# A change to a kernel

A Trainium2 kernel in Tile. Each change is traced through the code before it is run; then its result is given, and at the end why.

## The inputs

From the reference program:

~~~python
kernel_name = 'mk_flamingo_gated_d1_seqx_r4_244abd'
def setup_inputs(seed: int=0):
    np.random.seed(seed)
    _w = jnp.asarray
    def _rec_inputs():
        import jax
        import jax.numpy as jnp
        _rk = jax.random.key(seed)
        x = -0.000125 + 0.9999 * jax.random.normal(jax.random.fold_in(_rk, 1), (4, 512, 512), jnp.float32)
        _lenS = 512 - jax.random.randint(jax.random.fold_in(_rk, 7), (4,), 0, max(1, 512 // 4) + 1, jnp.int32)
        _lenS2 = 512 - jax.random.randint(jax.random.fold_in(_rk, 8), (4,), 0, max(1, 512 // 4) + 1, jnp.int32)
        itok_BxS_13_99985 = jax.random.randint(jax.random.fold_in(_rk, 11), (4, 512), 13, 99986, jnp.int32)
        _ctx_2048P = jax.random.normal(jax.random.fold_in(_rk, 12), (4, 16, 512), jnp.float32)
        _ctx_2048c = jax.random.dirichlet(jax.random.fold_in(_rk, 512), 0.3 * jnp.ones((16,), jnp.float32), (4, 512))
        _ctx_2048t = jnp.einsum('bsk,bkd->bsd', _ctx_2048c, _ctx_2048P)
        _ctx_2048t = _ctx_2048t * jax.lax.rsqrt(jnp.mean(jnp.square(_ctx_2048t)) + 1e-12) * 0.953939
        ctx_2048 = 6.82029e-06 + 0.0200006 * (_ctx_2048t + 0.3 * jax.random.normal(jax.random.fold_in(_rk, 612), (4, 512, 512), jnp.float32))
        _g = jax.random.normal(jax.random.fold_in(_rk, 9001), (2, 1), jnp.float32)
        _g = jnp.sign(_g) * jnp.maximum(jnp.abs(_g), 1.0) + (_g == 0) * 1.0
        g_xattn = _g[0]
        g_ffn = _g[1]
        return (x, itok_BxS_13_99985, ctx_2048, g_xattn, g_ffn)
    x, itok_BxS_13_99985, ctx_2048, g_xattn, g_ffn = _rec_inputs()
    def _L0_xattn_setup():
        import jax, jax.numpy as jnp
        import numpy as np
        B, S, D = (4, 1024, 512)
        E = 4
        F = 2048 // E
        VOCAB = 25000
        key = jax.random.key(seed)
        k1, k2, k3, k4, k5 = jax.random.split(key, 5)
        hidden_states = jax.random.normal(k1, (B, S, D), dtype=jnp.float32)
        token_ids = jax.random.randint(k2, (B, S), 0, VOCAB, dtype=jnp.int64)
        Wg = jax.random.normal(k3, (E, F, D), dtype=jnp.float32) * 0.02
        Wu = jax.random.normal(k4, (E, F, D), dtype=jnp.float32) * 0.02
        Wd = jax.random.normal(k5, (E, D, F), dtype=jnp.float32) * 0.02
        return {'hidden_states': hidden_states, 'token_ids': token_ids, 'Wg': Wg, 'Wu': Wu, 'Wd': Wd}
    _L0_xattn_all = _L0_xattn_setup()
    _L0_xattn_in = {k: v for k, v in _L0_xattn_all.items() if k in ()}
    del _L0_xattn_all
    def _L0_ffn_setup():
        import jax, jax.numpy as jnp
        import numpy as np
        TOP_K = 2
        key = jax.random.key(seed)
        ks = jax.random.split(key, 5)
        B, S, D, INTER, E = (4, 512, 512, 512, 8)
        x = jax.random.normal(ks[0], (B, S, D), dtype=jnp.float32)
        w1 = jax.random.normal(ks[1], (INTER, D), dtype=jnp.float32) * (1.0 / np.sqrt(D))
        w3 = jax.random.normal(ks[2], (INTER, INTER), dtype=jnp.float32) * (1.0 / np.sqrt(INTER))
        w2 = jax.random.normal(ks[3], (D, INTER), dtype=jnp.float32) * (1.0 / np.sqrt(INTER))
        wr = jax.random.normal(ks[4], (E, D), dtype=jnp.float32) * (1.0 / np.sqrt(D))
        return {'x': x, 'w1': w1, 'w3': w3, 'w2': w2, 'wr': wr}
    _L0_ffn_all = _L0_ffn_setup()
    _L0_ffn_in = {k: v for k, v in _L0_ffn_all.items() if k in ('w1', 'w3', 'w2', 'wr')}
    del _L0_ffn_all
    return {'x': x, 'itok_BxS_13_99985': itok_BxS_13_99985, 'ctx_2048': ctx_2048, 'g_xattn': g_xattn, 'g_ffn': g_ffn, 'L0_ffn_w1': _L0_ffn_in['w1'], 'L0_ffn_w3': _L0_ffn_in['w3'], 'L0_ffn_w2': _L0_ffn_in['w2'], 'L0_ffn_wr': _L0_ffn_in['wr']}
~~~

## The kernel

This version passes the check below.

~~~python
from contextlib import ExitStack
import concourse.bass as bass
import concourse.tile as tile
from concourse import mybir
from concourse.masks import make_identity
from concourse._compat import with_exitstack
F32 = mybir.dt.float32
I32 = mybir.dt.int32
AF = mybir.ActivationFunctionType
ALU = mybir.AluOpType
AX = mybir.AxisListType
P = 128
EPS = 1e-5
BOUNDS = (6250.0, 12500.0, 18750.0)
@with_exitstack
def tile_gated_moe_ffn(
    ctx: ExitStack,
    tc: tile.TileContext,
    x: bass.AP,
    ids: bass.AP,
    ctxT: bass.AP,
    g_xattn: bass.AP,
    g_ffn: bass.AP,
    w1T: bass.AP,
    w3T: bass.AP,
    w2T: bass.AP,
    wrT: bass.AP,
    out: bass.AP,
):
    nc = tc.nc
    NT, D = x.shape
    E = ctxT.shape[0] // D
    NR = wrT.shape[1]
    KC = D // P
    TB = 512
    NB = NT // TB
    TT = TB // P
    const = ctx.enter_context(tc.tile_pool(name="const", bufs=1))
    big = ctx.enter_context(tc.tile_pool(name="big", bufs=1))
    xp = ctx.enter_context(tc.tile_pool(name="xp", bufs=10))
    work = ctx.enter_context(tc.tile_pool(name="work", bufs=4))
    maskp = ctx.enter_context(tc.tile_pool(name="maskp", bufs=2))
    small = ctx.enter_context(tc.tile_pool(name="small", bufs=4))
    ps_mm = ctx.enter_context(tc.tile_pool(name="ps_mm", bufs=4, space=bass.MemoryType.PSUM))
    ps_tp = ctx.enter_context(tc.tile_pool(name="ps_tp", bufs=3, space=bass.MemoryType.PSUM))
    ps_acc = ctx.enter_context(tc.tile_pool(name="ps_acc", bufs=1, space=bass.MemoryType.PSUM))
    xs, idt = {}, {}
    def load_block(b):
        ib = maskp.tile([P, TB], I32, tag="ids", bufs=1, name=f"ids_{b}")
        nc.gpsimd.dma_start(ib, ids[0:1, b * TB : (b + 1) * TB].to_broadcast([P, TB]))
        idt[b] = ib
        for t in range(TT):
            xt = xp.tile([P, D], F32, tag="x", name=f"x_{b}_{t}")
            r0 = b * TB + t * P
            nc.sync.dma_start(xt, x[r0 : r0 + P, :])
            xs[b, t] = xt
    load_block(0)
    gates = const.tile([P, 2], F32, tag="gates", name="gates")
    nc.gpsimd.dma_start(gates[:, 0:1], g_xattn.to_broadcast([P, 1]))
    nc.gpsimd.dma_start(gates[:, 1:2], g_ffn.to_broadcast([P, 1]))
    cts = []
    for e in range(E):
        ct = const.tile([P, KC, D], F32, tag=f"ct{e}", name=f"ct{e}")
        nc.sync.dma_start(ct, ctxT[e * D : (e + 1) * D, :].rearrange("(k p) f -> p k f", p=P))
        cts.append(ct)
    def load_w(src, name):
        w = const.tile([P, KC, src.shape[1]], F32, tag=name, name=name)
        nc.gpsimd.dma_start(w, src.rearrange("(k p) f -> p k f", p=P))
        return w
    ident = const.tile([P, P], F32, tag="ident", name="ident")
    make_identity(nc, ident)
    rank = const.tile([P, TT, NR], F32, tag="rank", name="rank")
    for e in range(NR):
        nc.vector.memset(rank[:, :, e : e + 1], float(NR - e))
    tg = const.tile([P, 2], F32, tag="tg", name="tg")
    nc.scalar.activation(tg, gates, AF.Tanh)
    wr = load_w(wrT, "wr")
    w1 = load_w(w1T, "w1")
    w3 = load_w(w3T, "w3")
    w2 = load_w(w2T, "w2")
    x_first = const.tile([NR, D], F32, tag="x_first", name="x_first")
    acc = ps_acc.tile([NR, D], F32, tag="acc", name="acc")
    def layernorm(tiles, name):
        mv = small.tile([P, TT, 2], F32, tag="mv", name=f"mv_{name}")
        for t, xt in enumerate(tiles):
            st = small.tile([P, 6], F32, tag="st", name=f"st_{name}_{t}")
            nc.vector.bn_stats(st, xt)
            nc.vector.bn_aggr(mv[:, t, :], st)
        v = small.tile([P, TT], F32, tag="v", name=f"v_{name}")
        nc.vector.tensor_scalar_add(v, mv[:, :, 1], EPS)
        sd = small.tile([P, TT], F32, tag="sd", name=f"sd_{name}")
        nc.scalar.activation(sd, v, AF.Sqrt)
        r = small.tile([P, TT], F32, tag="r", name=f"r_{name}")
        nc.vector.reciprocal(r, sd)
        q = small.tile([P, TT], F32, tag="q", name=f"q_{name}")
        nc.vector.tensor_mul(q, r, r)
        nc.vector.tensor_mul(q, q, v)
        nc.vector.tensor_scalar(q, q, -0.5, 1.5, ALU.mult, ALU.add)
        rs = small.tile([P, TT], F32, tag="rs", name=f"rs_{name}")
        nc.vector.tensor_mul(rs, r, q)
        hs = []
        for t, xt in enumerate(tiles):
            h = work.tile([P, D], F32, tag="h", name=f"h_{name}_{t}")
            nc.vector.tensor_scalar(
                h, xt, mv[:, t, 0:1], rs[:, t : t + 1], ALU.subtract, ALU.mult
            )
            hs.append(h)
        return hs
    def transposed(hs, k, name):
        tp = ps_tp.tile([P, TB], F32, tag="tp", name=f"tp_{name}_{k}")
        for t, h in enumerate(hs):
            nc.tensor.transpose(
                tp[:, t * P : (t + 1) * P], h[:, k * P : (k + 1) * P], ident
            )
        return tp
    masks = {}
    def make_masks(b):
        ib = idt.pop(b)
        ms = [
            maskp.tile([P, TB], F32, tag=f"mask{e}", name=f"mask_{b}_{e}") for e in range(E)
        ]
        ge2 = work.tile([P, TB], F32, tag="tmp", name=f"ge2_{b}")
        nc.vector.tensor_single_scalar(ms[0], ib, BOUNDS[0], op=ALU.is_lt)
        nc.vector.tensor_single_scalar(ge2, ib, BOUNDS[1], op=ALU.is_ge)
        nc.vector.tensor_single_scalar(ms[3], ib, BOUNDS[2], op=ALU.is_ge)
        nc.vector.scalar_tensor_tensor(ms[1], ib, BOUNDS[0], ge2, ALU.is_ge, ALU.subtract)
        nc.vector.tensor_sub(ms[2], ge2, ms[3])
        masks[b] = ms
    def prepare(b):
        make_masks(b)
        hs = layernorm([xs[b, t] for t in range(TT)], f"a{b}")
        hm = big.tile([P, E, KC, TB], F32, tag="hm", name=f"hm_{b}")
        for k in range(KC):
            tp = transposed(hs, k, f"a{b}")
            for e in range(E):
                nc.vector.tensor_mul(hm[:, e, k, :], tp, masks[b][e])
        return hm
    def experts_up(b, hm):
        zs = [ps_mm.tile([P, TB], F32, tag="mm", name=f"z_{b}_{m}") for m in range(KC)]
        for e in range(E):
            for m in range(KC):
                for k in range(KC):
                    nc.tensor.matmul(
                        zs[m],
                        cts[e][:, k, m * P : (m + 1) * P],
                        hm[:, e, k, :],
                        start=(e == 0 and k == 0),
                        stop=(e == E - 1 and k == KC - 1),
                    )
        gm = big.tile([P, E, KC, TB], F32, tag="gm", name=f"gm_{b}")
        for m in range(KC):
            gu = work.tile([P, TB], F32, tag="tmp", name=f"gu_{b}_{m}")
            nc.scalar.activation(gu, zs[m], AF.Sigmoid)
            nc.vector.tensor_mul(gu, gu, zs[m])
            nc.vector.tensor_mul(gu, gu, zs[m])
            for e in range(E):
                nc.vector.tensor_mul(gm[:, e, m, :], gu, masks[b][e])
        masks.pop(b)
        return gm
    def experts_down(b, gm):
        for t in range(TT):
            y = ps_mm.tile([P, D], F32, tag="mm", name=f"y_{b}_{t}")
            for e in range(E):
                for m in range(KC):
                    nc.tensor.matmul(
                        y,
                        gm[:, e, m, t * P : (t + 1) * P],
                        cts[e][:, m, :],
                        start=(e == 0 and m == 0),
                        stop=(e == E - 1 and m == KC - 1),
                    )
            xt = xs[b, t]
            nc.vector.scalar_tensor_tensor(xt, y, tg[:, 0:1], xt, ALU.mult, ALU.add)
            r0 = b * TB + t * P
            skip = NR if r0 == 0 else 0
            if skip:
                nc.scalar.copy(x_first, xt[:NR, :])
            nc.sync.dma_start(out[r0 + skip : r0 + P, :], xt[skip:, :])
    def route(b, lg):
        def st(name, shape=(P, TT, NR)):
            return small.tile(list(shape), F32, tag=name, name=f"{name}_{b}")
        def wide(a):
            return a.unsqueeze(2).to_broadcast([P, TT, NR])
        def first_max(src, i):
            mx = st(f"mx{i}", (P, TT))
            nc.vector.tensor_reduce(mx, src, AX.X, ALU.max)
            oh = st(f"oh{i}")
            nc.vector.tensor_tensor(oh, src, wide(mx), ALU.is_equal)
            nc.vector.tensor_mul(oh, oh, rank)
            rk = st(f"rk{i}", (P, TT))
            nc.vector.tensor_reduce(rk, oh, AX.X, ALU.max)
            nc.vector.tensor_tensor(oh, oh, wide(rk), ALU.is_equal)
            return mx, oh
        l1 = st("l1")
        nc.vector.tensor_copy(l1, lg)
        m1, oh1 = first_max(l1, 1)
        l2 = st("l2")
        nc.vector.scalar_tensor_tensor(l2, oh1, -1e30, l1, ALU.mult, ALU.add)
        m2, oh2 = first_max(l2, 2)
        d = st("d", (P, TT))
        nc.vector.tensor_sub(d, m1, m2)
        p1 = st("p1", (P, TT))
        nc.scalar.activation(p1, d, AF.Sigmoid)
        p2 = st("p2", (P, TT))
        nc.scalar.activation(p2, d, AF.Sigmoid, scale=-1.0)
        g = st("g")
        nc.vector.tensor_tensor(g, oh1, wide(p1), ALU.mult)
        nc.vector.tensor_tensor(oh2, oh2, wide(p2), ALU.mult)
        nc.vector.tensor_add(g, g, oh2)
        return g
    def ffn_in(b):
        hs = layernorm([xs.pop((b, t)) for t in range(TT)], f"f{b}")
        hT = big.tile([P, KC, TB], F32, tag="hT", name=f"hT_{b}")
        for k in range(KC):
            nc.scalar.copy(hT[:, k, :], transposed(hs, k, f"f{b}"))
        lg = ps_tp.tile([P, TT, NR], F32, tag="tp", name=f"lg_{b}")
        for t in range(TT):
            for k in range(KC):
                nc.tensor.matmul(
                    lg[:, t, :],
                    hT[:, k, t * P : (t + 1) * P],
                    wr[:, k, :],
                    start=(k == 0),
                    stop=(k == KC - 1),
                )
        g = route(b, lg)
        s1 = big.tile([P, KC, TB], F32, tag="s1", name=f"s1_{b}")
        for m in range(KC):
            u = ps_mm.tile([P, TB], F32, tag="mm", name=f"u_{b}_{m}")
            for k in range(KC):
                nc.tensor.matmul(
                    u,
                    w1[:, k, m * P : (m + 1) * P],
                    hT[:, k, :],
                    start=(k == 0),
                    stop=(k == KC - 1),
                )
            sg = work.tile([P, TB], F32, tag="tmp", name=f"sg1_{b}_{m}")
            nc.scalar.activation(sg, u, AF.Sigmoid)
            nc.vector.tensor_mul(s1[:, m, :], sg, u)
        return g, s1
    def ffn_mid(b, g, s1):
        s2s = []
        for t in range(TT):
            u = ps_mm.tile([P, D], F32, tag="mm", name=f"v_{b}_{t}")
            for k in range(KC):
                nc.tensor.matmul(
                    u,
                    s1[:, k, t * P : (t + 1) * P],
                    w3[:, k, :],
                    start=(k == 0),
                    stop=(k == KC - 1),
                )
            s2 = work.tile([P, D], F32, tag="s2", name=f"s2_{b}_{t}")
            nc.scalar.activation(s2, u, AF.Sigmoid)
            nc.vector.tensor_mul(s2, s2, u)
            s2s.append(s2)
        for t, s2 in enumerate(s2s):
            nc.tensor.matmul(
                acc,
                g[:, t, :],
                s2,
                start=(b == 0 and t == 0),
                stop=(b == NB - 1 and t == TT - 1),
            )
    hm = prepare(0)
    mid = None
    for b in range(NB):
        if b + 1 < NB:
            load_block(b + 1)
        gm = experts_up(b, hm)
        if b:
            mid = ffn_in(b - 1)
        experts_down(b, gm)
        if b + 1 < NB:
            hm = prepare(b + 1)
        if b:
            ffn_mid(b - 1, *mid)
    mid = ffn_in(NB - 1)
    ffn_mid(NB - 1, *mid)
    a = work.tile([NR, D], F32, tag="tmp", name="a")
    nc.vector.tensor_copy(a, acc)
    aT = const.tile([P, KC, NR], F32, tag="aT", name="aT")
    tp = ps_tp.tile([P, KC, NR], F32, tag="tp", name="tp_a")
    for k in range(KC):
        nc.tensor.transpose(tp[:, k, :], a[:, k * P : (k + 1) * P], ident[:NR, :NR])
    nc.vector.tensor_copy(aT, tp)
    o = ps_mm.tile([NR, D], F32, tag="mm", name="o")
    for k in range(KC):
        nc.tensor.matmul(o, aT[:, k, :], w2[:, k, :], start=(k == 0), stop=(k == KC - 1))
    ob = work.tile([NR, D], F32, tag="tmp", name="ob")
    nc.vector.scalar_tensor_tensor(ob, o, tg[:NR, 1:2], x_first, ALU.mult, ALU.add)
    nc.sync.dma_start(out[0:NR, :], ob)
def kernel(
    x, itok_BxS_13_99985, ctx_2048, g_xattn, g_ffn, L0_ffn_w1, L0_ffn_w3, L0_ffn_w2, L0_ffn_wr
):
    import numpy as np
    import concourse.bacc as bacc
    from concourse.bass_utils import run_bass_kernel_spmd
    x = np.asarray(x)
    B, S, D = x.shape
    c = np.asarray(ctx_2048)
    given = {
        "x": x.reshape(B * S, D),
        "ids": np.asarray(itok_BxS_13_99985).reshape(1, B * S),
        "ctxT": c.transpose(0, 2, 1).reshape(-1, D),
        "g_xattn": np.asarray(g_xattn).reshape(1, 1),
        "g_ffn": np.asarray(g_ffn).reshape(1, 1),
        "w1T": np.asarray(L0_ffn_w1).T,
        "w3T": np.asarray(L0_ffn_w3).T,
        "w2T": np.asarray(L0_ffn_w2).T,
        "wrT": np.asarray(L0_ffn_wr).T,
    }
    nc = bacc.Bacc("TRN2", target_bir_lowering=False, num_devices=1)
    arrays, args = {}, []
    for name, a in given.items():
        a = np.ascontiguousarray(a)
        arrays[f"in_{name}_dram"] = a
        args.append(
            nc.dram_tensor(
                f"in_{name}_dram", a.shape, mybir.dt.from_np(a.dtype), kind="ExternalInput"
            ).ap()
        )
    args.append(nc.dram_tensor("out_0_dram", (B * S, D), F32, kind="ExternalOutput").ap())
    with tile.TileContext(nc) as tc:
        tile_gated_moe_ffn(tc, *args)
    r = run_bass_kernel_spmd(nc, [arrays], core_ids=[0])
    return np.asarray(r.results[0]["out_0_dram"]).reshape(B, S, D)
~~~

## The check

Each version is built for the chip and then run in the instruction-level simulator with its race detector on. The run must end, and the outputs must be finite and agree with the reference within bounds. A version can fail by a data race, a semaphore race, a deadlock, NaN or inf, wrong values, a read of memory that it has not written, or a refusal by the build. The simulator fills memory that was never written with NaN and refuses most reads of bytes that still belong to an earlier tile. Tile gives a tile its slot at its first write; tiles of one tag take their slots in the order in which the code first writes them, while other ready work may be reordered; a deadlock over slots is found when the kernel is built.

## Change 1, to the kernel above

~~~diff
--- before.py
+++ after.py
@@ -5,10 +5,13 @@
 from concourse.masks import make_identity
 from concourse._compat import with_exitstack
 F32 = mybir.dt.float32
+BF16 = mybir.dt.bfloat16
 I32 = mybir.dt.int32
 AF = mybir.ActivationFunctionType
 ALU = mybir.AluOpType
 AX = mybir.AxisListType
+PE = mybir.EngineType.PE
+ACT = mybir.EngineType.Activation
 P = 128
 EPS = 1e-5
 BOUNDS = (6250.0, 12500.0, 18750.0)
@@ -32,150 +35,270 @@
     E = ctxT.shape[0] // D
     NR = wrT.shape[1]
     KC = D // P
+    NJ = NT // P
+    NP = NJ + E - 1
     TB = 512
     NB = NT // TB
     TT = TB // P
     const = ctx.enter_context(tc.tile_pool(name="const", bufs=1))
-    big = ctx.enter_context(tc.tile_pool(name="big", bufs=1))
-    xp = ctx.enter_context(tc.tile_pool(name="xp", bufs=10))
-    work = ctx.enter_context(tc.tile_pool(name="work", bufs=4))
-    maskp = ctx.enter_context(tc.tile_pool(name="maskp", bufs=2))
+    xp = ctx.enter_context(tc.tile_pool(name="xp", bufs=5))
+    work = ctx.enter_context(tc.tile_pool(name="work", bufs=3))
+    s1p = ctx.enter_context(tc.tile_pool(name="s1p", bufs=2))
     small = ctx.enter_context(tc.tile_pool(name="small", bufs=4))
     ps_mm = ctx.enter_context(tc.tile_pool(name="ps_mm", bufs=4, space=bass.MemoryType.PSUM))
     ps_tp = ctx.enter_context(tc.tile_pool(name="ps_tp", bufs=3, space=bass.MemoryType.PSUM))
     ps_acc = ctx.enter_context(tc.tile_pool(name="ps_acc", bufs=1, space=bass.MemoryType.PSUM))
-    xs, idt = {}, {}
-    def load_block(b):
-        ib = maskp.tile([P, TB], I32, tag="ids", bufs=1, name=f"ids_{b}")
-        nc.gpsimd.dma_start(ib, ids[0:1, b * TB : (b + 1) * TB].to_broadcast([P, TB]))
-        idt[b] = ib
-        for t in range(TT):
-            xt = xp.tile([P, D], F32, tag="x", name=f"x_{b}_{t}")
-            r0 = b * TB + t * P
-            nc.sync.dma_start(xt, x[r0 : r0 + P, :])
-            xs[b, t] = xt
-    load_block(0)
-    gates = const.tile([P, 2], F32, tag="gates", name="gates")
-    nc.gpsimd.dma_start(gates[:, 0:1], g_xattn.to_broadcast([P, 1]))
-    nc.gpsimd.dma_start(gates[:, 1:2], g_ffn.to_broadcast([P, 1]))
-    cts = []
+    def ct_(shape, dtype, name):
+        return const.tile(list(shape), dtype, tag=name, name=name)
+    idt = ct_([P, NJ], I32, "idt")
+    nc.sync.dma_start(idt, ids)
+    gates = ct_([P, 2], F32, "gates")
+    nc.scalar.dma_start(gates[:, 0:1], g_xattn.to_broadcast([P, 1]))
+    nc.scalar.dma_start(gates[:, 1:2], g_ffn.to_broadcast([P, 1]))
+    cts = ct_([P, E * KC * D], F32, "cts")
     for e in range(E):
-        ct = const.tile([P, KC, D], F32, tag=f"ct{e}", name=f"ct{e}")
-        nc.sync.dma_start(ct, ctxT[e * D : (e + 1) * D, :].rearrange("(k p) f -> p k f", p=P))
-        cts.append(ct)
+        nc.sync.dma_start(
+            cts[:, e * KC * D : (e + 1) * KC * D].rearrange("p (k f) -> p k f", k=KC),
+            ctxT[e * D : (e + 1) * D, :].rearrange("(k p) f -> p k f", p=P),
+        )
     def load_w(src, name):
-        w = const.tile([P, KC, src.shape[1]], F32, tag=name, name=name)
-        nc.gpsimd.dma_start(w, src.rearrange("(k p) f -> p k f", p=P))
+        w = ct_([P, KC, src.shape[1]], F32, name)
+        nc.sync.dma_start(w, src.rearrange("(k p) f -> p k f", p=P))
         return w
-    ident = const.tile([P, P], F32, tag="ident", name="ident")
-    make_identity(nc, ident)
-    rank = const.tile([P, TT, NR], F32, tag="rank", name="rank")
-    for e in range(NR):
-        nc.vector.memset(rank[:, :, e : e + 1], float(NR - e))
-    tg = const.tile([P, 2], F32, tag="tg", name="tg")
-    nc.scalar.activation(tg, gates, AF.Tanh)
+    w1 = load_w(w1T, "w1")
     wr = load_w(wrT, "wr")
-    w1 = load_w(w1T, "w1")
     w3 = load_w(w3T, "w3")
     w2 = load_w(w2T, "w2")
-    x_first = const.tile([NR, D], F32, tag="x_first", name="x_first")
+    cum = ct_([P, E + 1, NJ], BF16, "cum")
+    nc.vector.memset(cum[:, 0, :], 1.0)
+    nc.vector.memset(cum[:, E, :], 0.0)
+    ones = ct_([P, P], BF16, "ones")
+    nc.vector.memset(ones, 1.0)
+    ones_f = ct_([P, E * NJ], F32, "ones_f")
+    nc.vector.memset(ones_f, 1.0)
+    ends = ct_([P, E + 1], F32, "ends")
+    nc.vector.memset(ends, 0.0)
+    tends = ct_([P, E + 1], F32, "tends")
+    nc.vector.memset(tends, 0.0)
+    before = ct_([P, P], BF16, "before")
+    nc.gpsimd.memset(before, -1.0)
+    nc.gpsimd.affine_select(
+        out=before, in_=before, pattern=[[-1, P]], compare_op=ALU.is_ge,
+        fill=0.0, base=0, channel_multiplier=1,
+    )
+    lane = ct_([P, P], BF16, "lane")
+    nc.gpsimd.iota(
+        lane, pattern=[[1, P]], base=0, channel_multiplier=0,
+        allow_small_or_imprecise_dtypes=True,
+    )
+    pass0 = ct_([P, NP + 1], F32, "pass0")
+    nc.gpsimd.iota(
+        pass0, pattern=[[P, NP + 1]], base=0, channel_multiplier=0,
+        allow_small_or_imprecise_dtypes=True,
+    )
+    row16 = ct_([P, 1], F32, "row16")
+    nc.gpsimd.iota(
+        row16, pattern=[[0, 1]], base=NJ, channel_multiplier=NJ,
+        allow_small_or_imprecise_dtypes=True,
+    )
+    jcol = ct_([P, NJ], BF16, "jcol")
+    nc.gpsimd.iota(
+        jcol, pattern=[[1, NJ]], base=0, channel_multiplier=0,
+        allow_small_or_imprecise_dtypes=True,
+    )
+    ident = ct_([P, P], F32, "ident")
+    make_identity(nc, ident)
+    rank = ct_([P, TT, NR], F32, "rank")
+    for e in range(NR):
+        nc.gpsimd.memset(rank[:, :, e : e + 1], float(NR - e))
+    tg = ct_([P, 2], F32, "tg")
+    nc.scalar.activation(tg, gates, AF.Tanh)
+    for e in range(1, E):
+        nc.vector.tensor_single_scalar(cum[:, e, :], idt, BOUNDS[e - 1], op=ALU.is_ge)
+    hot = ct_([P, E, NJ], BF16, "hot")
+    nc.vector.tensor_sub(hot, cum[:, 0:E, :], cum[:, 1 : E + 1, :])
+    cnt = ps_mm.tile([P, 2, E, NJ], F32, tag="mm", name="cnt")
+    nc.tensor.matmul(cnt[:, 0], ones, hot, start=True, stop=True)
+    nc.tensor.matmul(cnt[:, 1], before, hot, start=True, stop=True)
+    incl = ct_([P, E, NJ], F32, "incl")
+    nc.vector.tensor_tensor_scan(
+        incl.rearrange("p e j -> p (e j)"), ones_f, cnt[:, 0].rearrange("p e j -> p (e j)"),
+        0.0, ALU.mult, ALU.add,
+    )
+    nc.vector.tensor_copy(ends[:, 1 : E + 1], incl[:, :, NJ - 1])
+    num = ct_([P, E], I32, "num")
+    nc.vector.scalar_tensor_tensor(
+        num, ends[:, 1 : E + 1], float(P - 1), ends[:, 0:E], ALU.add, ALU.subtract
+    )
+    nc.vector.tensor_scalar(
+        num, num, 7, 7, ALU.logical_shift_right, ALU.logical_shift_left
+    )
+    nc.vector.tensor_tensor_scan(tends[:, 1 : E + 1], ones_f[:, 0:E], num, 0.0, ALU.mult, ALU.add)
+    shift = ct_([P, E], F32, "shift")
+    nc.vector.tensor_sub(shift, tends[:, 0:E], ends[:, 0:E])
+    place = ct_([P, E, NJ], F32, "place")
+    nc.vector.tensor_add(place, incl, cnt[:, 1])
+    nc.vector.tensor_tensor(
+        place, place, shift.unsqueeze(2).to_broadcast([P, E, NJ]), ALU.add
+    )
+    nc.vector.tensor_mul(place, place, hot)
+    padded = ct_([P, NJ], I32, "padded")
+    with nc.allow_low_precision("whole numbers below 4096"):
+        nc.vector.tensor_reduce(padded, place.rearrange("p e j -> p j e"), AX.X, ALU.add)
+    lanes_i = ct_([P, NJ], I32, "lanes_i")
+    nc.vector.tensor_single_scalar(lanes_i, padded, P - 1, op=ALU.bitwise_and)
+    lanes = ct_([P, NJ], F32, "lanes")
+    nc.vector.tensor_copy(lanes, lanes_i)
+    ge = ct_([P, NJ, NP + 1], BF16, "ge")
+    nc.vector.tensor_tensor(
+        ge,
+        padded.unsqueeze(2).to_broadcast([P, NJ, NP + 1]),
+        pass0.unsqueeze(1).to_broadcast([P, NJ, NP + 1]),
+        ALU.is_ge,
+    )
+    inpass = ct_([P, NJ, NP], BF16, "inpass")
+    nc.vector.tensor_sub(inpass, ge[:, :, 0:NP], ge[:, :, 1 : NP + 1])
+    what = ct_([P, NJ, 2, NP], BF16, "what")
+    nc.vector.tensor_scalar(what[:, :, 0, :], inpass, row16, None, ALU.mult)
+    nc.vector.tensor_tensor(
+        what[:, :, 1, :], inpass, jcol.unsqueeze(2).to_broadcast([P, NJ, NP]), ALU.mult
+    )
+    atlane = ct_([P, NJ, P], BF16, "atlane")
+    tok_ps = ps_mm.tile([P, 2, NP], F32, tag="mm", name="tok_ps")
+    for j in range(NJ):
+        nc.vector.tensor_scalar(atlane[:, j, :], lane, lanes[:, j : j + 1], None, ALU.is_equal)
+        nc.tensor.matmul(
+            tok_ps.rearrange("p c n -> p (c n)"),
+            atlane[:, j, :],
+            what[:, j].rearrange("p c n -> p (c n)"),
+            start=(j == 0),
+            stop=(j == NJ - 1),
+        )
+    tok = ct_([P, NP], F32, "tok")
+    nc.vector.tensor_reduce(tok, tok_ps.rearrange("p c n -> p n c"), AX.X, ALU.add)
+    from_row = ct_([P, NP], I32, "from_row")
+    nc.vector.tensor_scalar(from_row, tok, -float(NJ), 0.0, ALU.add, ALU.max)
+    later = ct_([P, E - 1, NP], F32, "later")
+    nc.vector.tensor_tensor(
+        later,
+        pass0[:, 0:NP].unsqueeze(1).to_broadcast([P, E - 1, NP]),
+        tends[:, 1:E].unsqueeze(2).to_broadcast([P, E - 1, NP]),
+        ALU.is_ge,
+    )
+    esum = ct_([P, NP], F32, "esum")
+    nc.vector.tensor_reduce(esum, later.rearrange("p e n -> p n e"), AX.X, ALU.add)
+    which = ct_([P, NP], I32, "which")
+    nc.vector.tensor_single_scalar(which, esum, float(KC * D), op=ALU.mult)
+    dshift = ct_([P, E - 1], F32, "dshift")
+    nc.vector.tensor_sub(dshift, shift[:, 1:E], shift[:, 0 : E - 1])
+    nc.vector.tensor_tensor(
+        later, later, dshift.unsqueeze(2).to_broadcast([P, E - 1, NP]), ALU.mult
+    )
+    ssum = ct_([P, NP], F32, "ssum")
+    nc.vector.tensor_reduce(ssum, later.rearrange("p e n -> p n e"), AX.X, ALU.add)
+    nc.vector.tensor_sub(ssum, pass0[:, 0:NP], ssum)
+    first = ct_([P, NP], I32, "first")
+    nc.vector.tensor_single_scalar(first, ssum, float(NT), op=ALU.min)
+    pad = ct_([P, NP], F32, "pad")
+    nc.vector.tensor_scalar(pad, tok, 1.0, float(4 * NT), ALU.is_lt, ALU.mult)
+    to_row = ct_([P, NP], I32, "to_row")
+    nc.vector.scalar_tensor_tensor(to_row, tok, -float(NJ), pad, ALU.add, ALU.add)
+    hT2 = ct_([P, KC, NT + P], F32, "hT2")
     acc = ps_acc.tile([NR, D], F32, tag="acc", name="acc")
-    def layernorm(tiles, name):
-        mv = small.tile([P, TT, 2], F32, tag="mv", name=f"mv_{name}")
-        for t, xt in enumerate(tiles):
-            st = small.tile([P, 6], F32, tag="st", name=f"st_{name}_{t}")
-            nc.vector.bn_stats(st, xt)
-            nc.vector.bn_aggr(mv[:, t, :], st)
-        v = small.tile([P, TT], F32, tag="v", name=f"v_{name}")
-        nc.vector.tensor_scalar_add(v, mv[:, :, 1], EPS)
-        sd = small.tile([P, TT], F32, tag="sd", name=f"sd_{name}")
-        nc.scalar.activation(sd, v, AF.Sqrt)
-        r = small.tile([P, TT], F32, tag="r", name=f"r_{name}")
-        nc.vector.reciprocal(r, sd)
-        q = small.tile([P, TT], F32, tag="q", name=f"q_{name}")
-        nc.vector.tensor_mul(q, r, r)
-        nc.vector.tensor_mul(q, q, v)
+    def layernorm(xt, name):
+        st = small.tile([P, 6], F32, tag="st", name=f"st_{name}")
+        nc.vector.bn_stats(st, xt)
+        mv = small.tile([P, 2], F32, tag="mv", name=f"mv_{name}")
+        nc.vector.bn_aggr(mv, st)
+        v = small.tile([P, 1], F32, tag="v", name=f"v_{name}")
+        nc.vector.tensor_scalar_add(v, mv[:, 1:2], EPS)
+        r = small.tile([P, 1], F32, tag="r", name=f"r_{name}")
+        nc.gpsimd.tensor_scalar(r, v, -0.5, None, ALU.pow)
+        q = small.tile([P, 1], F32, tag="q", name=f"q_{name}")
+        nc.vector.scalar_tensor_tensor(q, r, v, r, ALU.mult, ALU.mult)
         nc.vector.tensor_scalar(q, q, -0.5, 1.5, ALU.mult, ALU.add)
-        rs = small.tile([P, TT], F32, tag="rs", name=f"rs_{name}")
+        rs = small.tile([P, 1], F32, tag="rs", name=f"rs_{name}")
         nc.vector.tensor_mul(rs, r, q)
-        hs = []
-        for t, xt in enumerate(tiles):
-            h = work.tile([P, D], F32, tag="h", name=f"h_{name}_{t}")
-            nc.vector.tensor_scalar(
-                h, xt, mv[:, t, 0:1], rs[:, t : t + 1], ALU.subtract, ALU.mult
+        h = work.tile([P, D], F32, tag="h", name=f"h_{name}")
+        nc.vector.tensor_scalar(h, xt, mv[:, 0:1], rs, ALU.subtract, ALU.mult)
+        return h
+    def transposed(h, name):
+        tp = ps_tp.tile([P, KC * P], F32, tag="tp", name=f"tp_{name}")
+        for k in range(KC):
+            nc.tensor.transpose(tp[:, k * P : (k + 1) * P], h[:, k * P : (k + 1) * P], ident)
+        return tp
+    xs, hTs, gTs, gs, hs2, mats = {}, {}, {}, {}, {}, {}
+    def gather(p):
+        xt = xp.tile([P, D], F32, tag="x", name=f"x_{p}")
+        nc.gpsimd.indirect_dma_start(
+            out=xt,
+            out_offset=None,
+            in_=x,
+            in_offset=bass.IndirectOffsetOnAxis(ap=from_row[:, p : p + 1], axis=0),
+        )
+        xs[p] = xt
+    def prepare(p):
+        h = layernorm(xs[p], f"a{p}")
+        tp = transposed(h, f"a{p}")
+        hT = work.tile([P, KC * P], F32, tag="hT", name=f"hT_{p}")
+        nc.scalar.copy(hT, tp)
+        hTs[p] = hT
+    def up(p):
+        at = nc.values_load(
+            which[0:1, p : p + 1],
+            engines=[PE],
+            min_val=0,
+            max_val=(E - 1) * KC * D,
+            skip_runtime_bounds_check_because="a sum of E - 1 comparisons, times KC * D",
+        )
+        mats[p] = [cts[:, bass.ds(at + k * D, D)] for k in range(KC)]
+        z = ps_mm.tile([P, D], F32, tag="mm", name=f"z_{p}")
+        hT = hTs.pop(p)
+        for k in range(KC):
+            nc.tensor.matmul(
+                z, hT[:, k * P : (k + 1) * P], mats[p][k], start=(k == 0), stop=(k == KC - 1)
             )
-            hs.append(h)
-        return hs
-    def transposed(hs, k, name):
-        tp = ps_tp.tile([P, TB], F32, tag="tp", name=f"tp_{name}_{k}")
-        for t, h in enumerate(hs):
-            nc.tensor.transpose(
-                tp[:, t * P : (t + 1) * P], h[:, k * P : (k + 1) * P], ident
+        g = work.tile([P, D], F32, tag="g", name=f"g_{p}")
+        nc.scalar.activation(g, z, AF.Sigmoid)
+        nc.vector.tensor_mul(g, g, z)
+        nc.vector.tensor_mul(g, g, z)
+        gs[p] = g
+    def turn(p):
+        tp = transposed(gs.pop(p), f"g{p}")
+        gT = work.tile([P, KC * P], F32, tag="gT", name=f"gT_{p}")
+        nc.scalar.copy(gT, tp)
+        gTs[p] = gT
+    def down(p):
+        y = ps_mm.tile([P, D], F32, tag="mm", name=f"y_{p}")
+        gT = gTs.pop(p)
+        for k in range(KC):
+            nc.tensor.matmul(
+                y, gT[:, k * P : (k + 1) * P], mats[p][k], start=(k == 0), stop=(k == KC - 1)
             )
-        return tp
-    masks = {}
-    def make_masks(b):
-        ib = idt.pop(b)
-        ms = [
-            maskp.tile([P, TB], F32, tag=f"mask{e}", name=f"mask_{b}_{e}") for e in range(E)
-        ]
-        ge2 = work.tile([P, TB], F32, tag="tmp", name=f"ge2_{b}")
-        nc.vector.tensor_single_scalar(ms[0], ib, BOUNDS[0], op=ALU.is_lt)
-        nc.vector.tensor_single_scalar(ge2, ib, BOUNDS[1], op=ALU.is_ge)
-        nc.vector.tensor_single_scalar(ms[3], ib, BOUNDS[2], op=ALU.is_ge)
-        nc.vector.scalar_tensor_tensor(ms[1], ib, BOUNDS[0], ge2, ALU.is_ge, ALU.subtract)
-        nc.vector.tensor_sub(ms[2], ge2, ms[3])
-        masks[b] = ms
-    def prepare(b):
-        make_masks(b)
-        hs = layernorm([xs[b, t] for t in range(TT)], f"a{b}")
-        hm = big.tile([P, E, KC, TB], F32, tag="hm", name=f"hm_{b}")
-        for k in range(KC):
-            tp = transposed(hs, k, f"a{b}")
-            for e in range(E):
-                nc.vector.tensor_mul(hm[:, e, k, :], tp, masks[b][e])
-        return hm
-    def experts_up(b, hm):
-        zs = [ps_mm.tile([P, TB], F32, tag="mm", name=f"z_{b}_{m}") for m in range(KC)]
-        for e in range(E):
-            for m in range(KC):
-                for k in range(KC):
-                    nc.tensor.matmul(
-                        zs[m],
-                        cts[e][:, k, m * P : (m + 1) * P],
-                        hm[:, e, k, :],
-                        start=(e == 0 and k == 0),
-                        stop=(e == E - 1 and k == KC - 1),
-                    )
-        gm = big.tile([P, E, KC, TB], F32, tag="gm", name=f"gm_{b}")
-        for m in range(KC):
-            gu = work.tile([P, TB], F32, tag="tmp", name=f"gu_{b}_{m}")
-            nc.scalar.activation(gu, zs[m], AF.Sigmoid)
-            nc.vector.tensor_mul(gu, gu, zs[m])
-            nc.vector.tensor_mul(gu, gu, zs[m])
-            for e in range(E):
-                nc.vector.tensor_mul(gm[:, e, m, :], gu, masks[b][e])
-        masks.pop(b)
-        return gm
-    def experts_down(b, gm):
-        for t in range(TT):
-            y = ps_mm.tile([P, D], F32, tag="mm", name=f"y_{b}_{t}")
-            for e in range(E):
-                for m in range(KC):
-                    nc.tensor.matmul(
-                        y,
-                        gm[:, e, m, t * P : (t + 1) * P],
-                        cts[e][:, m, :],
-                        start=(e == 0 and m == 0),
-                        stop=(e == E - 1 and m == KC - 1),
-                    )
-            xt = xs[b, t]
-            nc.vector.scalar_tensor_tensor(xt, y, tg[:, 0:1], xt, ALU.mult, ALU.add)
-            r0 = b * TB + t * P
-            skip = NR if r0 == 0 else 0
-            if skip:
-                nc.scalar.copy(x_first, xt[:NR, :])
-            nc.sync.dma_start(out[r0 + skip : r0 + P, :], xt[skip:, :])
+        mats.pop(p)
+        xt = xs.pop(p)
+        nc.vector.scalar_tensor_tensor(xt, y, tg[:, 0:1], xt, ALU.mult, ALU.add)
+        nc.gpsimd.indirect_dma_start(
+            out=out,
+            out_offset=bass.IndirectOffsetOnAxis(ap=to_row[:, p : p + 1], axis=0),
+            in_=xt,
+            in_offset=None,
+            bounds_check=NT - 1,
+            oob_is_err=False,
+        )
+        hs2[p] = layernorm(xt, f"f{p}")
+    def place_out(p):
+        tp = transposed(hs2.pop(p), f"f{p}")
+        at = nc.values_load(
+            first[0:1, p : p + 1],
+            engines=[ACT],
+            min_val=max(0, p - (E - 1)) * P,
+            max_val=min(p * P, NT),
+            skip_runtime_bounds_check_because="P * pass less the pads before it, at most NT",
+        )
+        nc.scalar.copy(
+            hT2[:, :, bass.ds(at, P)], tp.rearrange("p (k t) -> p k t", k=KC)
+        )
     def route(b, lg):
         def st(name, shape=(P, TT, NR)):
             return small.tile(list(shape), F32, tag=name, name=f"{name}_{b}")
@@ -208,38 +331,35 @@
         nc.vector.tensor_tensor(oh2, oh2, wide(p2), ALU.mult)
         nc.vector.tensor_add(g, g, oh2)
         return g
-    def ffn_in(b):
-        hs = layernorm([xs.pop((b, t)) for t in range(TT)], f"f{b}")
-        hT = big.tile([P, KC, TB], F32, tag="hT", name=f"hT_{b}")
-        for k in range(KC):
-            nc.scalar.copy(hT[:, k, :], transposed(hs, k, f"f{b}"))
-        lg = ps_tp.tile([P, TT, NR], F32, tag="tp", name=f"lg_{b}")
-        for t in range(TT):
-            for k in range(KC):
-                nc.tensor.matmul(
-                    lg[:, t, :],
-                    hT[:, k, t * P : (t + 1) * P],
-                    wr[:, k, :],
-                    start=(k == 0),
-                    stop=(k == KC - 1),
-                )
-        g = route(b, lg)
-        s1 = big.tile([P, KC, TB], F32, tag="s1", name=f"s1_{b}")
+    def ffn(b):
+        c0 = b * TB
+        s1 = s1p.tile([P, KC, TB], F32, tag="s1", name=f"s1_{b}")
         for m in range(KC):
             u = ps_mm.tile([P, TB], F32, tag="mm", name=f"u_{b}_{m}")
             for k in range(KC):
                 nc.tensor.matmul(
                     u,
                     w1[:, k, m * P : (m + 1) * P],
-                    hT[:, k, :],
+                    hT2[:, k, c0 : c0 + TB],
                     start=(k == 0),
                     stop=(k == KC - 1),
                 )
-            sg = work.tile([P, TB], F32, tag="tmp", name=f"sg1_{b}_{m}")
+            sg = work.tile([P, TB], F32, tag="sg", name=f"sg1_{b}_{m}")
             nc.scalar.activation(sg, u, AF.Sigmoid)
             nc.vector.tensor_mul(s1[:, m, :], sg, u)
-        return g, s1
-    def ffn_mid(b, g, s1):
+            yield
+        lg = ps_tp.tile([P, TT, NR], F32, tag="tp", name=f"lg_{b}")
+        for t in range(TT):
+            for k in range(KC):
+                nc.tensor.matmul(
+                    lg[:, t, :],
+                    hT2[:, k, c0 + t * P : c0 + (t + 1) * P],
+                    wr[:, k, :],
+                    start=(k == 0),
+                    stop=(k == KC - 1),
+                )
+        g = route(b, lg)
+        yield
         s2s = []
         for t in range(TT):
             u = ps_mm.tile([P, D], F32, tag="mm", name=f"v_{b}_{t}")
@@ -251,10 +371,12 @@
                     start=(k == 0),
                     stop=(k == KC - 1),
                 )
-            s2 = work.tile([P, D], F32, tag="s2", name=f"s2_{b}_{t}")
+            s2 = work.tile([P, D], F32, tag="s2", bufs=5, name=f"s2_{b}_{t}")
             nc.scalar.activation(s2, u, AF.Sigmoid)
             nc.vector.tensor_mul(s2, s2, u)
             s2s.append(s2)
+            if t < TT - 1:
+                yield
         for t, s2 in enumerate(s2s):
             nc.tensor.matmul(
                 acc,
@@ -263,24 +385,43 @@
                 start=(b == 0 and t == 0),
                 stop=(b == NB - 1 and t == TT - 1),
             )
-    hm = prepare(0)
-    mid = None
-    for b in range(NB):
-        if b + 1 < NB:
-            load_block(b + 1)
-        gm = experts_up(b, hm)
-        if b:
-            mid = ffn_in(b - 1)
-        experts_down(b, gm)
-        if b + 1 < NB:
-            hm = prepare(b + 1)
-        if b:
-            ffn_mid(b - 1, *mid)
-    mid = ffn_in(NB - 1)
-    ffn_mid(NB - 1, *mid)
-    a = work.tile([NR, D], F32, tag="tmp", name="a")
+        yield
+    AHEAD = 3
+    for p in range(AHEAD):
+        gather(p)
+    prepare(0)
+    prepare(1)
+    waiting, running = [], []
+    for i in range(NP + 2):
+        if i < NP:
+            up(i)
+        if i >= 2:
+            place_out(i - 2)
+            q = i - 2
+            if q >= E + 2 and (q - E - 2) % TT == 0:
+                running.append(ffn((q - E - 2) // TT))
+        if running:
+            if next(running[0], 0) == 0:
+                running.pop(0)
+        if 1 <= i <= NP:
+            down(i - 1)
+        if i < NP:
+            turn(i)
+        if i + AHEAD < NP:
+            gather(i + AHEAD)
+        if running:
+            if next(running[0], 0) == 0:
+                running.pop(0)
+        if i + 2 < NP:
+            prepare(i + 2)
+    for r in running:
+        for _ in r:
+            pass
+    x_first = ct_([NR, D], F32, "x_first")
+    nc.sync.dma_start(x_first, out[0:NR, :])
+    a = work.tile([NR, D], F32, tag="a", name="a")
     nc.vector.tensor_copy(a, acc)
-    aT = const.tile([P, KC, NR], F32, tag="aT", name="aT")
+    aT = ct_([P, KC, NR], F32, "aT")
     tp = ps_tp.tile([P, KC, NR], F32, tag="tp", name="tp_a")
     for k in range(KC):
         nc.tensor.transpose(tp[:, k, :], a[:, k * P : (k + 1) * P], ident[:NR, :NR])
@@ -288,7 +429,7 @@
     o = ps_mm.tile([NR, D], F32, tag="mm", name="o")
     for k in range(KC):
         nc.tensor.matmul(o, aT[:, k, :], w2[:, k, :], start=(k == 0), stop=(k == KC - 1))
-    ob = work.tile([NR, D], F32, tag="tmp", name="ob")
+    ob = work.tile([NR, D], F32, tag="a", name="ob")
     nc.vector.scalar_tensor_tensor(ob, o, tg[:NR, 1:2], x_first, ALU.mult, ALU.add)
     nc.sync.dma_start(out[0:NR, :], ob)
 def kernel(
@@ -302,7 +443,7 @@
     c = np.asarray(ctx_2048)
     given = {
         "x": x.reshape(B * S, D),
-        "ids": np.asarray(itok_BxS_13_99985).reshape(1, B * S),
+        "ids": np.asarray(itok_BxS_13_99985).reshape(P, -1),
         "ctxT": c.transpose(0, 2, 1).reshape(-1, D),
         "g_xattn": np.asarray(g_xattn).reshape(1, 1),
         "g_ffn": np.asarray(g_ffn).reshape(1, 1),
~~~

### Trace

1. Diff in order.
 - Names: BF16, PE, ACT are added. NJ = 16, NP = 19, NT = 2048, E = 4, KC = 4, NR = 8.
 - Pools: `big` and `maskp` go; `xp` 5, `work` 3, `s1p` 2; PSUM stays 4 + 3 + 1 banks.
 - Loads: ids as [128,16], one `cts` of 8192 columns, weights on sync.
 - Index maths: `cum`, `hot`, `cnt`, `incl`, `ends`, `num`, `tends`, `shift`, `place`, `padded`, `lanes`, `ge`, `what`, `tok`, `from_row`, `which`, `first`, `to_row`.
 - Per pass: `gather`, `prepare`, `up`, `turn`, `down` (scatter to `out`), `place_out` into `hT2` at a register offset.
 - `ffn` becomes a generator reading `hT2`; `s2` gets 5 slots. The driver runs 21 trips.
 - Tail: `x_first` is read back from `out`. Host: ids reshaped to (128, 16).

2. Space. cts 32768, w1/w2/w3 24576, hT2 4·2176·4 = 34816, s1 16384, x 10240, work tags h, hT, g, gT, sg, a 6·3·2048 = 36864, s2 10240: 165888 bytes. atlane adds 4096, x_first 2048, and the rest is several KiB. This is far below about 208 KiB. PSUM is 8 banks; `cnt` takes 512 bytes and `tok_ps` 152, one bank each.

3. Ranks. `before` is -1 where p - f >= 0. So `cnt[:, 1]` at row f is minus the count of rows p >= f in column j. `incl` is the running total over (e, j), seeded 0. Their sum is the tokens ahead of (f, j): zero-based and sorted by expert. `ends[:, 1:5]` is filled from `incl[:, :, NJ - 1]`, while column 0 stays at the memset 0. `num` = (count + 127), shifted right and left by 7 as int32, gives a multiple of 128. `tends` is its scan, and `shift` the pads ahead of each expert. Each vector op has at most one PSUM input.

4. Is bf16 exact here? `row16` = 16(p+1), at most 2048, has an 8-bit significand p+1 <= 128, so it is exact. `jcol` <= 15 and `lane` <= 127 are exact. `hot` is 0 or 1, sums are in fp32. `place` is fp32 and `padded` int32, with the reduction wrapped in `allow_low_precision`.

5. Token lookup. `ge` compares with pass0 = 0, 128, ..., 2432; its difference marks one pass. Positions are at most 2048 + 4·127 = 2556 by a crude bound, but total passes are floor-limited: the sum of ceil(c/128) with sum c = 2048 is at most 16 + 3 = 19, so positions are < 2432. The matmul over p gives tok = 16(p+1) + j in one lane and pass. The row is tok - 16 = 16p + j, which matches `reshape(P, -1)`. An empty lane has tok 0: `from_row` = max(-16, 0) = 0, `to_row` = -16 + 8192 = 8176 > 2047, dropped by `bounds_check=NT - 1` with `oob_is_err=False`. Each real row is scattered once, so no duplicate destination index arises.

6. Matrix choice. `later` is 1 for each tends[1..3] <= 128p, the sum is 0..3, times 2048. Largest slice: 6144 + 1536 + 512 = 8192, the width of `cts`. In `up`, z[token, D] = hT.T @ cts_k equals the old product transposed; `down` uses the same slices, as the old code did.

7. `first`. `esum` is taken before `later` is multiplied in place. Telescoping `dshift` gives shift of the current expert, so first = 128p - pads. Pads are at most 381 < 384, so min_val (p-3)·128 holds. Trailing empty passes clamp to 2048 and write 2048..2175, inside NT + P.

8. Are the columns of a block ready? `ffn(0)` is appended after `place_out(6)`. Seven passes less three ended experts leave 896 - 381 = 515 >= 512 real columns. For b = 3, q = 18 is the last pass, i = 20. A middle case b = 1: q = 10, 1408 - 381 = 1027 >= 1024. Pad columns of pass q are overwritten by pass q+1 on ACT, and Tile emits the semaphores for these tile accesses. Later passes start above a block already handed over, so even an incomplete range estimate leaves no late overwrite of its bytes.

9. Do PE reads of `hT2` wait for the register-offset copies? The accesses are on a Tile tile, with min and max given to `values_load`; Tile emits the semaphores for tile accesses. How it bounds a dynamic slice is not printed.

10. Slots. x: at trip i, `gather(i+3)` takes the slot of x_{i-2}, whose `down` was in trip i-1; five slots suffice. h order is a0, a1, a2, f0, a3, f1, a4...: a4 at trip 2 needs f0's slot, read by `place_out(0)` earlier in trip 2. f1 needs a2's slot, already transposed. hT: hT_{i+2} needs hT_{i-1}, consumed by `up(i-1)`. gT lives one trip. s2: four live, five slots. ps_mm: z, u, y each get evacuated by instructions right behind them. No cycle appears.

11. Generator. It yields None, so `== 0` is true only at exhaustion; 9 yields plus the end take 10 steps, five trips per block against four between appends. The backlog is drained in order by the tail loop. `acc` has its own bank with start at b = 0, t = 0 and stop at the last, so groups never mix there. `lg` groups are sequential in one bank.

12. Layernorm. `r` = v^-0.5 on GpSimd from SBUF to SBUF, then one Newton step r(1.5 - 0.5·r²v); v > 0 through EPS. The operands are legal in memory terms. The Trainium skill does not list pow per engine.

13. DRAM. `nc.sync.dma_start(x_first, out[0:NR, :])` reads rows that some GpSimd scatter wrote. "DMA: Bandwidth & Descriptors" says that only a completion semaphore orders dependent DMAs, so a tracked dependency on `out` is required. Tile tracks RAW, WAR and WAW for each instruction; whether this covers the kernel's output tensor under an indirect write is not printed. The final write to these rows follows `ob`, which follows `x_first`, so it adds no separate hazard.

14. Registers. Each `at` on PE lives from `up(p)` to `down(p)`, two at a time in code order; ACT values are used at once. Loads could be hoisted, with 19 per engine in all; the printed lines show no limit exceeded.

15. Weighing. Arithmetic, bounds, coverage and slots close with numbers. The riskiest access is the read-back of `out[0:NR, :]`; it rests on dependency tracking of `out`, the next on the dynamic slices of `hT2`, closed by the tile's tracked accesses. No certain failure was found, so a pass is the forecast, with a DRAM race the leading alternative.

Verdict before the run: it passes the check (chance of passing: 75 in 100).

### Result

The version was refused by the build.

~~~text
AssertionError: tensor_scalar on nc.gpsimd: op0=pow and op1=bypass must each be one of bypass, add, subtract, mult, max, min, is_equal, is_gt, is_ge, is_le, is_lt, the Pool engine's TENSOR_SCALAR op set (neuron-cc: NCC_IXCG966 "Instruction engine check failed (Pool)"; a bit-vector op pair is a Vector-engine-only form there, NCC_IBIR766). not_equal and the bit-vector ops run on nc.vector.tensor_scalar; divide, pow, mod and abs_max on neither engine's tensor_scalar
  line 467, in kernel: tile_gated_moe_ffn(tc, *args)
  line 392, in tile_gated_moe_ffn: prepare(0)
  line 241, in prepare: h = layernorm(xs[p], f"a{p}")
  line 216, in layernorm: nc.gpsimd.tensor_scalar(r, v, -0.5, None, ALU.pow)
~~~

## Trying a fix

The message refuses `nc.gpsimd.tensor_scalar(r, v, -0.5, None, ALU.pow)`: `op0=pow` is outside the Pool engine's TENSOR_SCALAR set, and pow is on neither engine's `tensor_scalar`. Change 1 put this line in place of the Sqrt activation and the reciprocal. The first call to reach it is `layernorm` in `prepare(0)`, after the index maths and three gathers were traced. Step 12 met the line but checked only its memory operands. Moving it to `nc.vector` would break the same rule. A repair has to supply r = v^-0.5 from legal instructions: a Sqrt on ScalarE, then VectorE's reciprocal, both in `r`, as the kernel before did with two tiles. `layernorm` is the only place with pow; the other GpSimd compute calls printed are memset, iota and affine_select.

~~~diff
--- before.py
+++ after.py
@@ -214,5 +214,6 @@
         nc.vector.tensor_scalar_add(v, mv[:, 1:2], EPS)
         r = small.tile([P, 1], F32, tag="r", name=f"r_{name}")
-        nc.gpsimd.tensor_scalar(r, v, -0.5, None, ALU.pow)
+        nc.scalar.activation(r, v, AF.Sqrt)
+        nc.vector.reciprocal(r, r)
         q = small.tile([P, 1], F32, tag="q", name=f"q_{name}")
         nc.vector.scalar_tensor_tensor(q, r, v, r, ALU.mult, ALU.mult)
~~~

Sqrt and reciprocal built in the kernel before, and the Newton step after them is unchanged, so values should agree. The reciprocal works in place on one column; no tile or byte is added. ScalarE now stands in each layernorm chain, but code order gives no slot cycle. What remains is what the refusal hid: register loads, dynamic slices of `cts` and `hT2`, the bounded scatter and the read-back of `out`. These weigh more than the patch. Chance of passing: 70 in 100.

The patched version passed the check.

The run confirms that the patched version builds and agrees with the reference in the simulator; it was not run on a chip. The patch cures the fault: the refused instruction is gone and `r` still holds the inverse square root for the same Newton step. It gives up one part of the change, a layernorm free of ScalarE: each `layernorm` call again needs a Sqrt there, between the Sigmoids and copies. The code shows no other place to mend. The try says that step 12 checked only memory operands; that is too little. Step 12 also checked the Newton arithmetic and that v > 0, and it remarked that pow was not settled engine by engine, but it did not follow that remark up.

## Why change 1 failed

The case is decided by the builder's rule on which ops an engine's `tensor_scalar` takes, and the rule comes from the message. It is applied as each instruction is traced, so the same line in the layernorm of `down` was never reached. Before the change, `AF.Sqrt` on ScalarE and `nc.vector.reciprocal` kept these lines clear of it.

On a chip. The build refuses this version, so no program exists and nothing reaches a chip.

The trace in hindsight. Step 12 visited the right line and stopped one question short. Its sentence is true but does not decide the case: "The operands are legal in memory terms." That settles where the operands lie, not whether the engine takes the op. The diff showed the risk: a sqrt and reciprocal pair on two engines became one `pow` on GpSimd, a pairing of op and engine found nowhere in the passing kernel. The exact refusal needed knowledge of the builder's rule.

Step 15 then ranked the DRAM read-back of `out[0:NR, :]` and the dynamic slices of `hT2` as the riskiest places and did not carry step 12 forward as open, so its forecast of a pass was wrong. The patched version keeps both of those accesses and passes the check. The space sum of 165888 bytes, the 19 passes, the 515 columns for block 0 and the slot order of `h` recount correctly.

To carry over. When a change moves arithmetic to another engine or brings in a new ALU op, check that exact pair of instruction and op against the engine's accepted set. If no list is at hand, keep the pair open as a build risk, above schedule worries.
